# A change to a kernel

A Trainium2 kernel in raw Bass. Each change is traced through the code before it is run; then its result is given, and at the end why.

## The inputs

From the reference program:

~~~python
kernel_name = 'mk_dlrm_tower_d1_rec_r8_b9d384'
~~~

The reference program's inputs, by name, type and shape:

~~~text
dense_ctx: float32 [2048, 16]
ids: int32 [2048, 32]
tbl_0: float32 [1250, 256]
tbl_1: float32 [12500, 256]
tbl_2: float32 [1000, 256]
tbl_3: float32 [1250, 256]
tbl_4: float32 [1000, 256]
tbl_5: float32 [1000, 256]
tbl_6: float32 [1000, 256]
tbl_7: float32 [1250, 256]
tbl_8: float32 [1000, 256]
tbl_9: float32 [1000, 256]
tbl_10: float32 [1250, 256]
tbl_11: float32 [1250, 256]
tbl_12: float32 [12500, 256]
tbl_13: float32 [12500, 256]
tbl_14: float32 [1000, 256]
tbl_15: float32 [12500, 256]
tbl_16: float32 [12500, 256]
tbl_17: float32 [1250, 256]
tbl_18: float32 [1000, 256]
tbl_19: float32 [12500, 256]
tbl_20: float32 [1250, 256]
tbl_21: float32 [12500, 256]
tbl_22: float32 [12500, 256]
tbl_23: float32 [1250, 256]
tbl_24: float32 [1000, 256]
tbl_25: float32 [1250, 256]
tbl_26: float32 [1000, 256]
tbl_27: float32 [1000, 256]
tbl_28: float32 [1250, 256]
tbl_29: float32 [1000, 256]
tbl_30: float32 [1000, 256]
tbl_31: float32 [1250, 256]
W_top1: float32 [512, 512]
b_top1: float32 [512]
W_top2: float32 [512, 256]
b_top2: float32 [256]
W_top3: float32 [256, 1]
~~~

## The kernel

This version passes the check below. Lines that stand in the diff are not repeated here, as marked.

~~~python
from contextlib import ExitStack
import numpy as np
import concourse.bass as bass
import concourse.mybir as mybir
FIELDS = 32
D = 256
P = 128
BATCH = 2048
CONTEXT = 16
HALF = FIELDS // 2
PAIRS = FIELDS * (FIELDS - 1) // 2
CYCLIC = FIELDS * (HALF - 1)
# ... lines 13 to 21 stand in the diff
def pair_order():
    upper = np.zeros((FIELDS, FIELDS), np.int64)
    rows, cols = np.triu_indices(FIELDS, k=1)
    upper[rows, cols] = upper[cols, rows] = np.arange(PAIRS)
    upper = upper[np.ix_(SLOTS, SLOTS)]
    order = [upper[i, (i + k) % FIELDS] for i in range(FIELDS) for k in range(1, HALF)]
    order += [upper[i, i + HALF] for i in range(HALF)]
    order += list(range(PAIRS, PAIRS + CONTEXT))
    return np.array(order)
def dlrm_tower(nc, dense_ctx, ids, small_ids, tables, w1, b1, w2, b2, w3, out):
    fp32 = mybir.dt.float32
    fp32r = mybir.dt.float32r
    int32 = mybir.dt.int32
    ALU = mybir.AluOpType
    ACT = mybir.ActivationFunctionType
    CHUNKS = D // P
    QUADS = P // FIELDS
    GROUPS = P // QUADS
    FEATURES = PAIRS + CONTEXT
    COLS = FIELDS - 1
    KC = FEATURES // P
    M1 = HIDDEN1 // P
    ZROW = FIELDS + HALF
# ... lines 45 to 84 stand in the diff
            return ctx.enter_context(nc.sbuf_tensor(name, shape, dt))
        def psum(name, shape):
            return ctx.enter_context(nc.psum_tensor(name, shape, fp32))
# ... lines 88 to 101 stand in the diff
        w2_sb = sbuf("w2_sb", [P, M1, HIDDEN2])
        w3_sb = sbuf("w3_sb", [P, HIDDEN2])
        b1_sb = sbuf("b1_sb", [P, M1])
        b2_sb = sbuf("b2_sb", [P, HIDDEN2])
        ident = sbuf("ident", [P, P])
# ... lines 107 to 120 stand in the diff
                 w1_sb[0:SP, :, :].rearrange("p k n -> p (k n)").rearrange("p (r d) -> p r d", r=SUB)]
        square = products[:, 0:COLS * ZROW].rearrange("p (i j) -> p i j", j=ZROW)
        diagonal = products[:, :].rearrange("p (i k) -> p i k", k=ZROW + 1)
        row_ids_in = [sem(f"row_ids_in{i}") for i in range(2)]
        ids_across_in = [sem(f"ids_across_in{i}") for i in range(IDS_RING)]
        dense_in = sem("dense_in")
# ... lines 127 to 143 stand in the diff
        gram_done = sem("gram_done")
        unfolded = sem("unfolded")
        wrapped = sem("wrapped")
        picked = sem("picked")
        ft_done = sem("ft_done")
        ft_kept = sem("ft_kept")
        h1_done = sem("h1_done")
        last_h1_done = sem("last_h1_done")
        h1_kept = sem("h1_kept")
        h2_done = sem("h2_done")
        h2_kept = sem("h2_kept")
        y_done = sem("y_done")
        y_turned = sem("y_turned")
        y_kept = sem("y_kept")
# ... lines 158 to 182 stand in the diff
                    sp.wait_ge(low_ready, i - STAGES + 1)
                table = tables[i].rearrange("(p r) d -> p r d", r=SUB)
                sp.dma_start(stage[i % STAGES][0:SP_WIDE, :, :], table[0:SP_WIDE, :, :],
                             ).then_inc(stage_in[i % STAGES], 16)
                sp.dma_start(stage[i % STAGES][SP_WIDE:SP, :, :], table[SP_WIDE:SP, :, :],
                             ).then_inc(stage_in[i % STAGES], 16)
            def load_dense(t):
                if t > 0:
                    sp.wait_ge(ft_done, t)
                sp.dma_start(features[:, PAIRS:FEATURES], dense_ctx[t * P:(t + 1) * P, :]).then_inc(dense_in, 16)
            sp.dma_start(row_ids[:, 0, :], ids[:, 0, :]).then_inc(row_ids_in[0], 16)
            load_ids(0)
            load_table(0)
            load_table(1)
            sp.dma_start(row_ids[:, 1:TILES, :], ids[:, 1:TILES, :]).then_inc(row_ids_in[1], 16)
            for n in range(1, IDS_RING):
# ... lines 199 to 239 stand in the diff
                               base=0, pattern=[[-1, P]], channel_multiplier=1).then_inc(ident_ready, 1)
            pool.iota(row_numbers[:, :], pattern=[[1, SUB]], base=0,
                      channel_multiplier=SUB).then_inc(row_numbers_ready, 1)
            for n in range(len(UNITS)):
                gather(n)
# ... lines 245 to 284 stand in the diff
                    at = g % BANK_GROUPS * COLS
                    for c in range(CHUNKS):
                        for q in range(QUADS):
                            s = q * FIELDS + g
                            last = pe.matmul(gram_ps[q * FIELDS:(q + 1) * FIELDS, g // BANK_GROUPS, at:at + COLS],
                                             turned[:, c, s, :], turned[:, c, s, 0:COLS],
                                             start=(c == 0), stop=(c == CHUNKS - 1))
                if portion == PARTS - 1:
                    last.then_inc(gram_done, 1)
            def turn_features(t):
                pe.wait_ge(picked, t * PICKS + 1)
                if t > 0:
                    pe.wait_ge(y_done, t)
                for c in range(KC):
                    if c == KC - 1:
                        pe.wait_ge(picked, (t + 1) * PICKS)
                        pe.wait_ge(dense_in, (t + 1) * 16)
                    last = pe.transpose(top_ps[:, c * P:(c + 1) * P], features[:, c * P:(c + 1) * P], ident[:, :])
                last.then_inc(ft_done, 1)
            def layer1(t, m):
                if m == 0:
                    pe.wait_ge(ft_kept, t + 1)
                    if t == 0:
                        pe.wait_ge(weights_in, 16 * LOADED)
                bank = last_h1[m] if t == TILES - 1 else top_ps
                for c in range(KC):
                    last = pe.matmul(bank[:, m * P:(m + 1) * P], w1_sb[:, c, m * P:(m + 1) * P],
                                     features_t[:, c, :], start=(c == 0), stop=(c == KC - 1))
                if t == TILES - 1:
                    last.then_inc(last_h1_done, 1)
                elif m == M1 - 1:
                    last.then_inc(h1_done, 1)
            def layer2(t):
                if t < TILES - 1:
                    pe.wait_ge(h1_kept, (t + 1) * M1)
                for c in range(M1):
                    if t == TILES - 1:
                        pe.wait_ge(h1_kept, t * M1 + c + 1)
                    last = pe.matmul((last_h2 if t == TILES - 1 else top_ps)[:, 0:HIDDEN2], hidden1[:, c, :],
                                     w2_sb[:, c, :], start=(c == 0), stop=(c == M1 - 1))
                last.then_inc(h2_done, 1)
            def keep_running(times):
# ... lines 327 to 364 stand in the diff
            layer2(TILES - 1)
            pe.wait_ge(y_done, TILES)
            pe.transpose(top_ps[0:TILES, 0:P], y_sb[:, :], ident[:, :]).then_inc(y_turned, 1)
# ... lines 368 to 395 stand in the diff
                               square[:, FIELDS - HALF + 1:COLS, 0:HALF], ACT.Copy).then_inc(wrapped, 1)
                act.wait_ge(wrapped, t + 1)
                if t > 0:
                    act.wait_ge(ft_done, t)
                else:
                    act.wait_ge(low_ready, SMALL)
                cyclic = features[:, 0:CYCLIC].rearrange("p (i k) -> p i k", i=FIELDS)
                act.activation(cyclic[:, 0:COLS, :], diagonal[:, 0:COLS, 1:HALF], ACT.Copy).then_inc(picked, 1)
                act.activation(cyclic[:, COLS, :], square[:, 0:HALF - 1, COLS], ACT.Copy).then_inc(picked, 1)
                act.activation(features[:, CYCLIC:PAIRS], diagonal[:, 0:HALF, HALF], ACT.Copy).then_inc(picked, 1)
            def keep_features(t):
                act.wait_ge(ft_done, t + 1)
                if t > 0:
                    act.wait_ge(h1_done, t)
                act.activation(features_t, top_ps[:, :].rearrange("p (k s) -> p k s", k=KC),
                               ACT.Copy).then_inc(ft_kept, 1)
            def keep_hidden1(t):
                if t < TILES - 1:
                    act.wait_ge(h1_done, t + 1)
                if t == 0:
                    act.wait_ge(weights_in, 16 * LOADED)
                else:
                    act.wait_ge(h2_done, t)
                for m in range(M1):
                    if t == TILES - 1:
                        act.wait_ge(last_h1_done, m + 1)
# ... lines 422 to 472 stand in the diff
            act.wait_ge(y_turned, 1)
            act.activation(y_rows, top_ps[0:TILES, 0:P], ACT.Copy).then_inc(y_kept, 1)
# ... lines 475 to 488 stand in the diff
                    dve.wait_ge(picked, t * PICKS)
                grams = gram_ps[:, :, 0:BANK_GROUPS * COLS].rearrange("p b (g j) -> p j b g", j=COLS)
                dve.transpose(square[:, 0:COLS, 0:FIELDS], grams).then_inc(unfolded, 1)
            def last_layers(t):
                dve.wait_ge(h2_done, t + 1)
                if t == 0:
                    dve.wait_ge(weights_in, 16 * LOADED)
                else:
                    dve.wait_ge(y_done, t)
                bank = last_h2 if t == TILES - 1 else top_ps
                biased = bank[:, HIDDEN2:2 * HIDDEN2]
                dve.tensor_tensor(biased, bank[:, 0:HIDDEN2], b2_sb[:, :], ALU.add).then_inc(h2_kept, 1)
                dve.wait_ge(h2_kept, t + 1)
                dve.scalar_tensor_tensor(out=weighted, in0=biased, scalar=0.0, in1=w3_sb[:, :],
                                         op0=ALU.max, op1=ALU.mult, accum_out=y_sb[:, t:t + 1]).then_inc(y_done, 1)
            def split_low(i):
# ... lines 505 to 525 stand in the diff
def kernel(**inputs):
    import concourse.bacc as bacc
    from concourse.bass_utils import run_bass_kernel_spmd
    nc = bacc.Bacc("TRN2", target_bir_lowering=False, num_devices=1)
    laid = {name: np.ascontiguousarray(a) for name, a in inputs.items()}
    laid["W_top1"] = np.ascontiguousarray(laid["W_top1"][pair_order()])
    by_slot = laid["ids"][:, SLOTS]
    laid["small_ids"] = np.ascontiguousarray(by_slot[:, :SMALL].T)
    laid["ids"] = np.ascontiguousarray(by_slot.reshape(TILES, P, FIELDS).transpose(1, 0, 2))
    laid["b_top1"] = np.ascontiguousarray(laid["b_top1"].reshape(-1, P).T)
    arrays, aps = {}, {}
    for name, a in laid.items():
        arrays[f"in_{name}"] = a
        aps[name] = nc.dram_tensor(f"in_{name}", a.shape, mybir.dt.from_np(a.dtype), kind="ExternalInput").ap()
    out = nc.dram_tensor("out_y", (BATCH, 1), mybir.dt.float32, kind="ExternalOutput").ap()
    dlrm_tower(nc, aps["dense_ctx"], aps["ids"], aps["small_ids"], [aps[f"tbl_{f}"] for f in SLOTS],
               aps["W_top1"], aps["b_top1"], aps["W_top2"], aps["b_top2"], aps["W_top3"], out)
    r = run_bass_kernel_spmd(nc, [arrays], core_ids=[0])
    return r.results[0]["out_y"]
~~~

## The check

Each version is built for the chip and then run in the instruction-level simulator with its race detector on. The run must end, and the outputs must be finite and agree with the reference within bounds. A version can fail by a data race, a semaphore race, a deadlock, NaN or inf, wrong values, a read of memory that it has not written, or a refusal by the build. The simulator fills memory that was never written with NaN and refuses most reads of bytes that still belong to an earlier tile. The race detector takes semaphore waits and drains, with what follows from them, as order. Queue order serves between TensorE's matmuls and transposes, except in the row-tile case below; on another engine it does not order a compute instruction's write after an earlier compute instruction's read, whatever the distance. It also counts as data races, when nothing orders them, two engines on one PSUM bank and 32-partition quadrant, reads included; two matmuls from different row tiles of one tiling mode into one bank and quadrant; and two Pool instructions in which different Q7 cores both read or both write the same 16 partitions, the cores being counted from each operand's start partition. A wait on an engine's compute instruction covers its earlier compute instructions. Most reads of SBUF or PSUM bytes last written under another tensor's name are refused, padding included.

## Change 1, to the kernel above

~~~diff
--- before.py
+++ after.py
@@ -13,9 +13,7 @@
 HIDDEN1 = 512
 HIDDEN2 = 256
 SMALL_ROWS = 1000
-EVEN_FIELDS = [2, 4, 5]
-ODD_FIELDS = [6, 8, 9]
-SMALL_FIELDS = EVEN_FIELDS + ODD_FIELDS
+SMALL_FIELDS = [2, 4, 5, 6, 8, 9, 14]
 SMALL = len(SMALL_FIELDS)
 SLOTS = SMALL_FIELDS + [f for f in range(FIELDS) if f not in SMALL_FIELDS]
 TILES = BATCH // P
@@ -45,40 +43,30 @@
     SUB = 8
     SP = SMALL_ROWS // SUB
     SP_WIDE = SP // 16 * 16
-    EVENS = len(EVEN_FIELDS)
-    PAIRED = [list(range(f, min(f + 2, FIELDS))) for f in range(SMALL, FIELDS, 2)]
-    ODD_PAIRED = [list(range(f, min(f + 2, SMALL))) for f in range(EVENS, SMALL, 2)]
-    UNITS = [(0, unit) for unit in PAIRED + ODD_PAIRED]
-    BEGIN = [0, len(UNITS)]
-    for later in range(1, TILES):
-        UNITS += [(later, unit) for unit in PAIRED]
-        BEGIN.append(len(UNITS))
-    PLACES = 9
-    ACT_UNITS = [0, 2, 6, 9, 12]
-    RING = 4
-    LOOK_AFTER = [3, 7, 11]
-    SPLIT_AFTER = [1, 4, 7, 10, 13]
-    EARLY_AFTER = [3, 4, 5, 6]
-    TURN_FEATURES_AFTER = 6
-    LAYER1_AFTER = 9
+    LOOKED = [3, 5] + [SMALL] * (TILES - 2)
+    U = FIELDS // 2
+    HOMES = (SMALL + 1) // 2
+    PLACES = 8
+    ORDER_FIRST = [4, 5, 6, 7, 2, 3] + list(range(8, U)) + [1, 0]
+    ORDER = [4, 5, 6, 0, 1, 7, 2, 3] + list(range(8, U))
+    UNITS = [(tile, u) for tile in range(TILES) for u in (ORDER if tile else ORDER_FIRST)]
+    ACT_UNITS = [0, 1, 4, 6, 8, 10, 12, 14]
+    RING = 3
+    LOOK_AFTER = [4, 8, 12]
+    SPLIT_AFTER = [1, 4, 7, 10, 13, 15]
+    EARLY_AFTER = [4, 5, 6]
+    TURN_FEATURES_AFTER = 7
+    LAYER1_AFTER = 10
     PARTS = 8
     GPP = GROUPS // PARTS
     BANK_GROUPS = GROUPS // 2
     STAGES = 2
-    IDS_RING = 3
-    OUTS = 4 * CHUNKS
-    LOOKUPS, FIRST = [], {}
-    for step in range(-1, TILES):
-        FIRST[step] = len(LOOKUPS)
-        n = step + 1
-        if step == -1:
-            LOOKUPS += [(f, 0, 2) for f in range(EVENS)]
-        elif n < TILES and n % 2 == 0:
-            LOOKUPS += [(f, n, 2) for f in range(EVENS)]
-        elif n < TILES:
-            LOOKUPS += [(f, n, min(2, TILES - n)) for f in range(EVENS, SMALL)]
-    FIRST[TILES] = len(LOOKUPS)
-    PRODUCTS = CHUNKS * SUB * 2
+    IDS_RING = 4
+    HOTS = 12
+    LOOKUPS, FIRST = [], [0]
+    for tile in range(TILES):
+        LOOKUPS += [(tile, f) for f in range(LOOKED[tile])]
+        FIRST.append(len(LOOKUPS))
     ctx = ExitStack()
     with ctx:
         def sbuf(name, shape, dt=fp32):
@@ -88,14 +76,14 @@
         def sem(name):
             return ctx.enter_context(nc.semaphore(name))
         row_ids = sbuf("row_ids", [P, TILES, FIELDS], int32)
-        ids_across = sbuf("ids_across", [P, IDS_RING, 2 * P], int32)
+        ids_across = sbuf("ids_across", [P, IDS_RING, P], int32)
         row_numbers = sbuf("row_numbers", [SP, SUB], int32)
-        minus_rows = sbuf("minus_rows", [SP, SUB])
-        one_hot = [sbuf(f"one_hot{i}", [SP, SUB, 2 * P], fp32r) for i in range(2)]
+        sub_row = sbuf("sub_row", [SP, SUB])
+        one_hot = sbuf("one_hot", [SP, HOTS, P], fp32r)
         small = sbuf("small", [SP, SMALL, SUB, 2, D], fp32r)
+        home_rows = sbuf("home_rows", [P, HOMES, 2, D])
         rows = sbuf("rows", [P, PLACES, 2, D])
         turned = sbuf("turned", [P, CHUNKS, P, FIELDS])
-        ahead = sbuf("ahead", [P, SMALL, CHUNKS, 2 * P])
         products = sbuf("products", [P, COLS * (ZROW + 1)])
         area = sbuf("area", [P, SUB * D])
         w1_sb = sbuf("w1_sb", [P, KC, HIDDEN1])
@@ -107,14 +95,14 @@
         y_sb = sbuf("y_sb", [P, TILES])
         gram_ps = psum("gram_ps", [P, 2, 512])
         turn_ps = [psum(f"turn_ps{i}", [P, 512]) for i in range(RING)]
-        look_ps = psum("look_ps", [P, 512])
+        look_ps = [psum(f"look_ps{i}", [P, 2, D]) for i in range(2)]
         top_ps = psum("top_ps", [P, KC * P])
         features = area[:, 0:FEATURES]
         features_t = area[:, FEATURES:2 * FEATURES].rearrange("p (k s) -> p k s", k=KC)
         hidden1 = area[:, 2 * FEATURES:3 * FEATURES].rearrange("p (m s) -> p m s", m=M1)
-        last_h1 = [top_ps, look_ps, turn_ps[0], turn_ps[1]]
-        last_h2 = turn_ps[2]
-        spare_ps = turn_ps[3]
+        last_h1 = [top_ps, turn_ps[0], turn_ps[1], turn_ps[2]]
+        last_h2 = look_ps[0].rearrange("p k d -> p (k d)")
+        spare_ps = look_ps[1].rearrange("p k d -> p (k d)")
         weighted = area[:, 3 * FEATURES:3 * FEATURES + HIDDEN2]
         y_rows = area[0:TILES, 0:P]
         stage = [area[0:SP, :].rearrange("p (r d) -> p r d", r=SUB),
@@ -127,17 +115,16 @@
         weights_in = sem("weights_in")
         stage_in = [sem(f"stage_in{i}") for i in range(STAGES)]
         gathered = [sem(f"gathered{i}") for i in range(PLACES)]
+        home_gathered = [sem(f"home_gathered{i}") for i in range(2 * HOMES)]
         row_numbers_ready = sem("row_numbers_ready")
         ident_zero = sem("ident_zero")
         ident_ready = sem("ident_ready")
-        minus_rows_ready = sem("minus_rows_ready")
-        distance_made = sem("distance_made")
+        sub_row_ready = sem("sub_row_ready")
         high_ready = sem("high_ready")
         low_ready = sem("low_ready")
         one_hot_made = sem("one_hot_made")
+        one_hot_used = sem("one_hot_used")
         looked_up = sem("looked_up")
-        look_kept = sem("look_kept")
-        placed = sem("placed")
         turn_done = sem("turn_done")
         act_kept = sem("act_kept")
         dve_kept = sem("dve_kept")
@@ -158,25 +145,40 @@
         y_out = sem("y_out")
         PICKS = 3
         LOADED = KC + 4
+        def looked(t, f):
+            return f < LOOKED[t]
         def by_act(n):
-            return n - BEGIN[UNITS[n][0]] in ACT_UNITS
+            return n % U in ACT_UNITS
         def n_act_kept(n):
             return sum(by_act(m) for m in range(n + 1))
         def n_dve_kept(n):
             return sum(not by_act(m) for m in range(n + 1))
+        def in_ring(n):
+            return sum(u >= HOMES for _, u in UNITS[:n + 1])
+        def place_of(n):
+            return (in_ring(n) - 1) % PLACES
         def n_gathered(n):
-            return 16 * sum(len(UNITS[m][1]) for m in range(n % PLACES, n + 1, PLACES))
+            return 32 * ((in_ring(n) - 1) // PLACES + 1)
+        def last_in_place(n):
+            t, u = UNITS[n]
+            if u < HOMES:
+                return UNITS.index((t - 1, u)) if t > 0 else None
+            if in_ring(n) <= PLACES:
+                return None
+            return next(m for m in range(n) if UNITS[m][1] >= HOMES and in_ring(m) == in_ring(n) - PLACES)
+        def row_of(n, j):
+            u = UNITS[n][1]
+            return home_rows[:, u, j, :] if u < HOMES else rows[:, place_of(n), j, :]
         def n_ids(n):
             return 16 * (n // IDS_RING + 1)
         block = ctx.enter_context(nc.Block())
         @block.sync
         def _(sp):
             def load_ids(n):
-                f, t, tiles = LOOKUPS[n]
+                t, f = LOOKUPS[n]
                 if n >= IDS_RING:
-                    sp.wait_ge(one_hot_made, n - IDS_RING + 1)
-                sp.dma_start(ids_across[:, n % IDS_RING, 0:tiles * P],
-                             small_ids[f, t * P:(t + tiles) * P].partition_broadcast(P),
+                    sp.wait_ge(one_hot_made, (n - IDS_RING + 1) * SUB)
+                sp.dma_start(ids_across[:, n % IDS_RING, :], small_ids[f, t * P:(t + 1) * P].partition_broadcast(P),
                              ).then_inc(ids_across_in[n % IDS_RING], 16)
             def load_table(i):
                 if i >= STAGES:
@@ -199,41 +201,44 @@
                 load_ids(n)
             load_table(2)
             load_table(3)
-            load_ids(3)
+            load_ids(4)
             load_table(4)
+            load_ids(5)
             load_table(5)
-            load_ids(4)
+            load_ids(6)
+            load_table(6)
             sp.dma_start(w2_sb[:, :, :], w2.rearrange("(k p) n -> p k n", p=P)).then_inc(weights_in, 16)
             sp.dma_start(w3_sb[:, :], w3.rearrange("n a -> (a n)").partition_broadcast(P)).then_inc(weights_in, 16)
             sp.dma_start(b1_sb[:, :], b1).then_inc(weights_in, 16)
             sp.dma_start(b2_sb[:, :], b2.partition_broadcast(P)).then_inc(weights_in, 16)
-            load_ids(5)
             sp.wait_ge(low_ready, SMALL)
             load_dense(0)
             for c in range(KC):
                 sp.dma_start(w1_sb[:, c, :], w1[c * P:(c + 1) * P, :]).then_inc(weights_in, 16)
-            for t in range(TILES):
-                if t + 2 in FIRST:
+            for n in range(FIRST[1] + IDS_RING, FIRST[2]):
+                load_ids(n)
+            for t in range(1, TILES):
+                load_dense(t)
+                if t + 1 < TILES:
                     for n in range(FIRST[t + 1], FIRST[t + 2]):
                         load_ids(n)
-                if t + 1 < TILES:
-                    load_dense(t + 1)
             sp.wait_ge(y_kept, 1)
             sp.dma_start(out.rearrange("(t p) a -> t (p a)", p=P), y_rows).then_inc(y_out, 16)
             sp.wait_ge(y_out, 16)
         @block.gpsimd
         def _(pool):
             def gather(n):
-                t, unit = UNITS[n]
-                if n == 0 or n == BEGIN[1]:
+                t, u = UNITS[n]
+                fields = [f for f in (2 * u, 2 * u + 1) if not looked(t, f)]
+                if n == 0 or n == U:
                     pool.wait_ge(row_ids_in[t], 16)
-                if n >= PLACES:
-                    pool.wait_ge(turn_done, n - PLACES + 1)
-                for j, f in enumerate(unit):
+                if fields and last_in_place(n) is not None:
+                    pool.wait_ge(turn_done, last_in_place(n) + 1)
+                for f in fields:
                     pool.indirect_dma_start(
-                        out=rows[:, n % PLACES, j, :], out_offset=None, in_=tables[f],
+                        out=row_of(n, f % 2), out_offset=None, in_=tables[f],
                         in_offset=bass.IndirectOffsetOnAxis(ap=row_ids[:, t, f:f + 1], axis=0),
-                    ).then_inc(gathered[n % PLACES], 16)
+                    ).then_inc(home_gathered[f] if u < HOMES else gathered[place_of(n)], 16)
             pool.memset(ident[:, :], 0.0).then_inc(ident_zero, 1)
             pool.wait_ge(ident_zero, 1)
             pool.affine_select(out=ident[:, :], in_=ident[:, :], compare_op=ALU.not_equal, fill=1.0,
@@ -245,40 +250,41 @@
         @block.tensor
         def _(pe):
             def turn(n):
-                _, unit = UNITS[n]
-                pe.wait_ge(gathered[n % PLACES], n_gathered(n))
+                t, u = UNITS[n]
+                if u >= HOMES:
+                    pe.wait_ge(gathered[place_of(n)], n_gathered(n))
+                else:
+                    for f in (2 * u, 2 * u + 1):
+                        if looked(t, f):
+                            pe.wait_ge(looked_up, FIRST[t] + f + 1)
+                        else:
+                            pe.wait_ge(home_gathered[f], 16 * sum(not looked(m, f) for m in range(t + 1)))
                 if n >= RING:
                     if by_act(n - RING):
                         pe.wait_ge(act_kept, n_act_kept(n - RING))
                     else:
                         pe.wait_ge(dve_kept, n_dve_kept(n - RING))
                 for c in range(CHUNKS):
-                    for j in range(len(unit)):
-                        at = (c * len(unit) + j) * P
-                        last = pe.transpose(turn_ps[n % RING][:, at:at + P],
-                                            rows[:, n % PLACES, j, c * P:(c + 1) * P], ident[:, :])
+                    for j in range(2):
+                        at = (c * 2 + j) * P
+                        last = pe.transpose(turn_ps[n % RING][:, at:at + P], row_of(n, j)[:, c * P:(c + 1) * P],
+                                            ident[:, :])
                 last.then_inc(turn_done, 1)
-            def look_up(n, first, end):
-                f, _, tiles = LOOKUPS[n]
-                width = tiles * P
-                if first == 0:
-                    pe.wait_ge(one_hot_made, n + 1)
-                    if n < SMALL:
+            def look_up(n, subrows):
+                _, f = LOOKUPS[n]
+                for r in subrows:
+                    if r == 0 and n < FIRST[3]:
                         pe.wait_ge(low_ready, f + 1)
-                    if n > 0:
-                        pe.wait_ge(look_kept, n)
-                for k in range(first, end):
-                    c, r, part = k // (2 * SUB), k // 2 % SUB, k % 2
-                    last = pe.matmul(look_ps[:, c * width:(c + 1) * width],
-                                     small[:, f, r, part, c * P:(c + 1) * P], one_hot[n % 2][:, r, 0:width],
-                                     start=(r == 0 and part == 0), stop=(r == SUB - 1 and part == 1))
-                if end == PRODUCTS:
-                    last.then_inc(looked_up, 1)
+                    if r == 0 and n >= 2:
+                        pe.wait_ge(looked_up, n - 1)
+                    pe.wait_ge(one_hot_made, n * SUB + r + 1)
+                    pe.matmul(look_ps[n % 2][:, :, :].rearrange("p k d -> p (k d)"), one_hot[:, (n * SUB + r) % HOTS, :],
+                              small[:, f, r, :, :].rearrange("p k d -> p (k d)"),
+                              start=(r == 0), stop=(r == SUB - 1)).then_inc(one_hot_used, 1)
             def gram(t, portion):
                 if portion == 0:
-                    pe.wait_ge(act_kept, n_act_kept(BEGIN[t + 1] - 1))
-                    pe.wait_ge(dve_kept, n_dve_kept(BEGIN[t + 1] - 1))
-                    pe.wait_ge(placed, 2 * t + 1)
+                    pe.wait_ge(act_kept, n_act_kept((t + 1) * U - 1))
+                    pe.wait_ge(dve_kept, n_dve_kept((t + 1) * U - 1))
                     if t > 0:
                         pe.wait_ge(unfolded, t)
                 for g in range(portion * GPP, (portion + 1) * GPP):
@@ -327,38 +333,37 @@
                 for _ in range(times):
                     pe.matmul(spare_ps[:, :], ident[:, :], w1_sb[:, 0, :], start=True, stop=True)
             def turn_all(t):
-                for i in range(len(EARLY_AFTER), BEGIN[t + 1] - BEGIN[t]):
-                    turn(BEGIN[t] + i)
+                for i in range(len(EARLY_AFTER), U):
+                    turn(t * U + i)
                     if i == TURN_FEATURES_AFTER:
                         turn_features(t - 1)
                     if LAYER1_AFTER <= i < LAYER1_AFTER + M1:
                         layer1(t - 1, i - LAYER1_AFTER)
             def look_between(t, k):
-                made = FIRST[t + 1] - FIRST[t]
-                for n in range(made):
-                    begin, end = (n * (PARTS + 1) + made - 1) // made, ((n + 1) * (PARTS + 1) + made - 1) // made
-                    if begin <= k < end:
-                        look_up(FIRST[t] + n, PRODUCTS * (k - begin) // (end - begin),
-                                PRODUCTS * (k + 1 - begin) // (end - begin))
+                made = (FIRST[t + 1] - FIRST[t]) * SUB
+                for at in range(made * k // (PARTS + 1), made * (k + 1) // (PARTS + 1)):
+                    look_up(FIRST[t] + at // SUB, [at % SUB])
             pe.wait_ge(ident_ready, 1)
-            for i in range(BEGIN[1]):
+            for i in range(U):
                 turn(i)
                 if i in LOOK_AFTER:
-                    look_up(LOOK_AFTER.index(i), 0, PRODUCTS)
+                    look_up(LOOK_AFTER.index(i), range(SUB))
             for t in range(TILES):
                 if t > 0:
                     turn_all(t)
                 for k in range(PARTS):
-                    look_between(t, k)
+                    if t + 1 < TILES:
+                        look_between(t + 1, k)
                     gram(t, k)
                     if t > 0 and k == 0:
                         layer2(t - 1)
                     if k in EARLY_AFTER and t + 1 < TILES:
-                        turn(BEGIN[t + 1] + EARLY_AFTER.index(k))
+                        turn((t + 1) * U + EARLY_AFTER.index(k))
                     if t == TILES - 1 and k > 0:
                         keep_running(1)
-                look_between(t, PARTS)
-            keep_running(3)
+                if t + 1 < TILES:
+                    look_between(t + 1, PARTS)
+            keep_running(2)
             turn_features(TILES - 1)
             for m in range(M1):
                 layer1(TILES - 1, m)
@@ -368,28 +373,13 @@
         @block.scalar
         def _(act):
             def keep_turned(n):
-                t, unit = UNITS[n]
+                t, u = UNITS[n]
                 act.wait_ge(turn_done, n + 1)
                 if t > 0:
                     act.wait_ge(gram_done, t)
-                f = unit[0]
-                act.activation(turned[:, :, :, f:f + len(unit)],
-                               turn_ps[n % RING][:, 0:CHUNKS * len(unit) * P].rearrange(
-                                   "p (c f s) -> p c s f", c=CHUNKS, f=len(unit)), ACT.Copy).then_inc(act_kept, 1)
-            def keep_looked_up(n):
-                f, _, tiles = LOOKUPS[n]
-                act.wait_ge(looked_up, n + 1)
-                act.activation(ahead[:, f, :, 0:tiles * P],
-                               look_ps[:, 0:CHUNKS * tiles * P].rearrange("p (c s) -> p c s", c=CHUNKS),
-                               ACT.Copy).then_inc(look_kept, 1)
-            def place(t):
-                act.wait_ge(look_kept, FIRST[t])
-                if t > 0:
-                    act.wait_ge(gram_done, t)
-                both = [(slice(0, EVENS), t % 2), (slice(EVENS, SMALL), 1 - t % 2)]
-                for fs, half in both if t > 0 else both[:1]:
-                    act.activation(turned[:, :, :, fs].rearrange("p c s f -> p f c s"),
-                                   ahead[:, fs, :, half * P:(half + 1) * P], ACT.Copy).then_inc(placed, 1)
+                act.activation(turned[:, :, :, 2 * u:2 * u + 2],
+                               turn_ps[n % RING][:, :].rearrange("p (c f s) -> p c s f", c=CHUNKS, f=2),
+                               ACT.Copy).then_inc(act_kept, 1)
             def pick(t):
                 act.wait_ge(unfolded, t + 1)
                 act.activation(square[:, FIELDS - HALF + 1:COLS, FIELDS:ZROW],
@@ -422,51 +412,25 @@
                     bank = last_h1[m] if t == TILES - 1 else top_ps
                     act.activation(hidden1[:, m, :], bank[:, m * P:(m + 1) * P], ACT.Relu,
                                    bias=b1_sb[:, m:m + 1]).then_inc(h1_kept, 1)
-            def make_one_hot(n):
-                _, _, tiles = LOOKUPS[n]
-                width = tiles * P
-                act.wait_ge(ids_across_in[n % IDS_RING], n_ids(n))
-                if n >= 2:
-                    act.wait_ge(looked_up, n - 1)
-                for r in range(SUB):
-                    act.activation(one_hot[n % 2][:, r, 0:width], ids_across[0:SP, n % IDS_RING, 0:width], ACT.Abs,
-                                   bias=minus_rows[:, r:r + 1]).then_inc(distance_made, 1)
-                act.wait_ge(distance_made, (n + 1) * SUB)
-                act.activation(one_hot[n % 2][:, :, 0:width], one_hot[n % 2][:, :, 0:width], ACT.Relu,
-                               bias=1.0, scale=-1.0).then_inc(one_hot_made, 1)
             def split_high(i):
                 act.wait_ge(stage_in[i % STAGES], 32 * (i // STAGES + 1))
                 act.activation(small[:, i, :, 0, :], stage[i % STAGES], ACT.Copy).then_inc(high_ready, 1)
             split_high(0)
-            act.wait_ge(minus_rows_ready, 1)
-            make_one_hot(0)
-            for i in range(BEGIN[1]):
+            for i in range(U):
                 if i in ACT_UNITS:
                     keep_turned(i)
                 if i in SPLIT_AFTER:
                     split_high(SPLIT_AFTER.index(i) + 1)
-                if i in LOOK_AFTER:
-                    make_one_hot(LOOK_AFTER.index(i) + 1)
-                    keep_looked_up(LOOK_AFTER.index(i))
-            place(0)
-            for t in range(TILES):
-                if t > 0:
-                    for i in ACT_UNITS[:2]:
-                        keep_turned(BEGIN[t] + i)
-                    if FIRST[t] > FIRST[t - 1]:
-                        keep_looked_up(FIRST[t] - 1)
-                    pick(t - 1)
-                    keep_turned(BEGIN[t] + ACT_UNITS[2])
-                    keep_features(t - 1)
-                    place(t)
-                    for i in ACT_UNITS[3:]:
-                        keep_turned(BEGIN[t] + i)
-                    keep_hidden1(t - 1)
-                for n in range(FIRST[t], FIRST[t + 1]):
-                    if n + 1 < len(LOOKUPS):
-                        make_one_hot(n + 1)
-                    if n < FIRST[t + 1] - 1:
-                        keep_looked_up(n)
+            for t in range(1, TILES):
+                for i in ACT_UNITS[:2]:
+                    keep_turned(t * U + i)
+                pick(t - 1)
+                for i in ACT_UNITS[2:4]:
+                    keep_turned(t * U + i)
+                keep_features(t - 1)
+                for i in ACT_UNITS[4:]:
+                    keep_turned(t * U + i)
+                keep_hidden1(t - 1)
             pick(TILES - 1)
             keep_features(TILES - 1)
             keep_hidden1(TILES - 1)
@@ -475,14 +439,13 @@
         @block.vector
         def _(dve):
             def keep_turned(n):
-                t, unit = UNITS[n]
+                t, u = UNITS[n]
                 dve.wait_ge(turn_done, n + 1)
                 if t > 0:
                     dve.wait_ge(gram_done, t)
-                f = unit[0]
-                dve.tensor_copy(turned[:, :, :, f:f + len(unit)],
-                                turn_ps[n % RING][:, 0:CHUNKS * len(unit) * P].rearrange(
-                                    "p (c f s) -> p c s f", c=CHUNKS, f=len(unit))).then_inc(dve_kept, 1)
+                dve.tensor_copy(turned[:, :, :, 2 * u:2 * u + 2],
+                                turn_ps[n % RING][:, :].rearrange("p (c f s) -> p c s f", c=CHUNKS, f=2),
+                                ).then_inc(dve_kept, 1)
             def unfold(t):
                 dve.wait_ge(gram_done, t + 1)
                 if t > 0:
@@ -505,21 +468,60 @@
                 dve.wait_ge(high_ready, i + 1)
                 dve.tensor_tensor(small[:, i, :, 1, :], stage[i % STAGES], small[:, i, :, 0, :],
                                   ALU.subtract).then_inc(low_ready, 1)
+            def make_one_hot(n, subrows):
+                if n >= len(LOOKUPS):
+                    return
+                dve.wait_ge(ids_across_in[n % IDS_RING], n_ids(n))
+                for r in subrows:
+                    at = n * SUB + r
+                    if at >= HOTS:
+                        dve.wait_ge(one_hot_used, at - HOTS + 1)
+                    dve.tensor_scalar(one_hot[:, at % HOTS, :], ids_across[0:SP, n % IDS_RING, :],
+                                      sub_row[:, r:r + 1], None, ALU.is_equal).then_inc(one_hot_made, 1)
+            def add_parts(n):
+                t, f = LOOKUPS[n]
+                dve.wait_ge(one_hot_used, (n + 1) * SUB)
+                if t > 0:
+                    dve.wait_ge(turn_done, UNITS.index((t - 1, f // 2)) + 1)
+                dve.tensor_tensor(home_rows[:, f // 2, f % 2, :], look_ps[n % 2][:, 0, :], look_ps[n % 2][:, 1, :],
+                                  ALU.add).then_inc(looked_up, 1)
+            early, late = range(HOTS - SUB), range(HOTS - SUB, SUB)
             dve.wait_ge(row_numbers_ready, 1)
-            dve.tensor_scalar(minus_rows[:, :], row_numbers[:, :], -1.0, None, ALU.mult).then_inc(minus_rows_ready, 1)
+            dve.tensor_copy(sub_row[:, :], row_numbers[:, :]).then_inc(sub_row_ready, 1)
+            dve.wait_ge(sub_row_ready, 1)
+            make_one_hot(0, range(SUB))
+            make_one_hot(1, early)
             split_low(0)
-            for i in range(BEGIN[1]):
+            for i in range(U):
                 if i not in ACT_UNITS:
                     keep_turned(i)
                 if i in SPLIT_AFTER:
                     split_low(SPLIT_AFTER.index(i) + 1)
+                if i in LOOK_AFTER:
+                    n = LOOK_AFTER.index(i)
+                    make_one_hot(n + 1, late)
+                    make_one_hot(n + 2, early)
+                    add_parts(n)
             for t in range(TILES):
                 if t > 0:
                     unfold(t - 1)
-                    for n in range(BEGIN[t], BEGIN[t + 1]):
-                        if not by_act(n):
-                            keep_turned(n)
-                if t > 0:
+                    mine = [t * U + i for i in range(U) if i not in ACT_UNITS]
+                    for n in mine[:2]:
+                        keep_turned(n)
+                    add_parts(FIRST[t + 1] - 1)
+                    for n in mine[2:]:
+                        keep_turned(n)
+                    make_one_hot(FIRST[t + 1], late)
+                    make_one_hot(FIRST[t + 1] + 1, early)
+                if t + 1 < TILES:
+                    for n in range(FIRST[t + 1], FIRST[t + 2] - 1):
+                        make_one_hot(n + 1, late)
+                        if n < FIRST[t + 2] - 2:
+                            make_one_hot(n + 2, early)
+                        add_parts(n)
+                        if t > 0 and n == FIRST[t + 1]:
+                            last_layers(t - 1)
+                else:
                     last_layers(t - 1)
             unfold(TILES - 1)
             last_layers(TILES - 1)
~~~

### Trace

1. Hunks in order.
- Constants: SMALL 6→7 and SLOTS follows.
- Plan: LOOKED=[3,5,7×14], U=16, HOMES=4, PLACES=8, RING=3, IDS_RING=4, HOTS=12. LOOKUPS run per tile, with FIRST=[0,3,8,15,…,106].
- SBUF: one `one_hot` ring of 12 slots, new `home_rows`, `ahead` removed, `small` grown.
- PSUM: three turn banks, two `look_ps`; `last_h1`, `last_h2` and `spare_ps` re-aliased.
- Semaphores: `home_gathered`, `one_hot_used` and `sub_row_ready` added; `look_kept`, `placed`, `distance_made` and `minus_rows_ready` dropped.
- SP: id loads and table loads reordered.
- Pool: gathers skip looked-up fields.
- PE: look-up per subrow with one-hot stationary, then both parts summed later.
- ACT: one-hots and placing removed.
- DVE: `make_one_hot`, `add_parts` and the loops around them.

2. SBUF, in bytes per partition: row_ids 2048, ids_across 2048, row_numbers and sub_row 64, one_hot 12·128·4=6144, small 7·16384=114688, home_rows 8192, rows 16384, turned 32768, products 31·49·4=6076, area 8192, w1 8192, w2 4096, w3 1024, b1 16, b2 1024, ident 512, y_sb 64. The sum is 211532, against about 212,800 usable. It fits, with only about 1,300 bytes left. PSUM is gram 2 + turn 3 + look 2 + top 1 = 8 banks, which is all of them.

3. Operands of the look-up. `one_hot[:, slot, :]` is [125,128] fp32r, `small[:, f, r, :, :]` flattens to 512 fp32r columns, and the output is one whole 2 KiB bank. That is legal. `tensor_scalar(... sub_row[:, r:r+1], None, ALU.is_equal)` compares an int32 stream with an fp32 pointer scalar; row numbers under 1000 are exact.

4. Operands of `add_parts`: `dve.tensor_tensor(home_rows..., look_ps[n % 2][:, 0, :], look_ps[n % 2][:, 1, :], ALU.add)`. Is it legal? Both inputs are in PSUM. The Trainium skill's PSUM page allows a VectorE instruction one tensor input from PSUM, and says that a second is read as zeros with no error. On the chip the low part would therefore be lost. Whether the builder refuses this is not shown; the page names no refusal. This stays an open fault: H if the builder checks, otherwise a loss of the low fp32r part.

5. Start-up on SP and DVE. `load_ids(4)` waits one_hot_made 8, `load_ids(5)` 16, `load_ids(6)` 24. DVE makes lookup 0 whole and 1 early (subrows 0..3). At i=4 it makes 1 late and 2 early, at i=8 2 late and 3 early, at i=12 3 late and 4 early. Splits fall at i=1,4,7,10,13,15. Table 4 waits low_ready 3 (i=4), table 5 waits 4 (i=7), table 6 waits 5 (i=10) behind ids 6 (i=8). No cycle appears. `load_dense(0)` and the w1 loads wait low_ready 7, so the staging areas are free.

6. Tile 0 after the start. DVE loops n in range(FIRST[1], FIRST[2]-1) = 3..6. n=3: 4 late, 5 early. n=4: 5 late, 6 early. n=5: 6 late, 7 early. n=6: 7 late, and `if n < FIRST[t + 2] - 2` is 6<6, false, so nothing early. one_hot_made is now 64, exactly lookups 0..7. PE's lookups 3..7 wait for at most 64, so tile 1's look-ups complete.

7. Who makes the early half of lookup 8? In t=1 DVE runs `make_one_hot(FIRST[t + 1], late)`, which is lookup 8 subrows 4..7, then `make_one_hot(FIRST[t + 1] + 1, early)`, which is lookup 9 subrows 0..3. Step 6 skipped lookup 8 early, and no other call names it. Four one-hots are never written, and four increments are missing. Is the shortage made good later? The loop n=8..13 continues with 9 late, 10 early and so on, so it is not.

8. The counts in tile 1. After 8 late the count is 68, after 9 early 72. PE's `pe.wait_ge(one_hot_made, n * SUB + r + 1)` for lookup 8 wants 65..72, so all pass. Subrows 0..3 read slots 4..7, which hold lookup 6's subrows 4..7: written bytes but wrong contents. DVE's at=76 waits one_hot_used 65, which PE reaches. n=8 brings the count to 80, n=9 to 88, n=12 (13 late, 14 early) to 112. n=13 makes 14 late and skips the early: 116. `add_parts(13)` wants one_hot_used 112, which needs made 112, so it passes. SP's ids 8..14 wait for at most 88, met at n=9.

9. Could `last_layers(0)` at n=8 block first? It wants h2_done 1. PE issues layer2(0) after gram(1,0); in portion 0 the look-ups are only steps 0..5 of lookup 8. It passes.

10. Lookup 14 covers at=112..119 and wants 113..120, while made stands at 116. Its steps are 48..55 of 56: portion 7 takes 43..48, and the final `look_between(t + 1, PARTS)` takes 49..55. PE passes at=113..115 and stops at at=116, waiting for 117. gram(1,7) was issued before that, so gram_done reaches 2.

11. Does DVE deliver the 117th? It leaves t=1, enters t=2 and runs `unfold(1)`, which gram_done 2 allows. Then `for n in mine[:2]: keep_turned(n)`: the positions outside ACT_UNITS begin 2, 3. Position 2 was turned early (EARLY_AFTER has three entries, positions 0..2). Position 3 needs turn_done 2·16+4=36, and that turn lies in PE's `turn_all(2)`, after the stalled `look_between(2, PARTS)`. The next `make_one_hot` on DVE follows `mine[2:]`, so DVE waits for PE and PE waits for DVE. No other engine increments one_hot_made. This is a cycle on every schedule.

12. Remaining places. The home row of tile 1, unit 0, at position 3 waits looked_up 5, given in tile 0; unit 2 at position 6 waits 8, given by `add_parts(7)` after positions 2 and 3 are kept. `add_parts` waits for the previous tile's turn_done before overwriting a home row, and a look-up bank is reused only after `looked_up` n-1. `spare_ps` runs only in the last tile, beyond the stall. `last_h2 = look_ps[0].rearrange` is called on a handle, whose support no printed line shows.

13. Weighing. The missing early half of lookup 8 starves PE at lookup 14 and closes a cycle with DVE's `keep_turned`, certain once the kernel runs. Its wrong one-hots come earlier but cannot reach a checked output, since the run never ends. The two-PSUM-input add might be refused at build, which would come first, but the skill describes it as silent. The forecast is a deadlock, with a build refusal the main alternative.

Verdict before the run: it deadlocks (chance of passing: 3 in 100).

### Result

The version was refused by the build.

~~~text
AssertionError: tensor_tensor: in0 and in1 cannot both be in PSUM; an instruction reads at most one non-scalar input from PSUM (copy one to SBUF first)
  line 543, in kernel: dlrm_tower(nc, aps["dense_ctx"], aps["ids"], aps["small_ids"], [aps[f"tbl_{f}"] for f in SLOTS],
  line 439, in dlrm_tower: @block.vector
  line 504, in _: add_parts(n)
  line 486, in add_parts: dve.tensor_tensor(home_rows[:, f // 2, f % 2, :], look_ps[n % 2][:, 0, :], look_ps[n % 2][:, 1, :],
~~~

## Trying a fix

Step 4 found it: `tensor_tensor` in `add_parts` names `look_ps` as in0 and in1. One part must reach SBUF; `home_rows` can hold it before an ordered in-place add. Step 7's missing early half must be made where `late` begins: lookup 8's ids load only after `ft_done`.

~~~diff
--- before.py
+++ after.py
@@ -126,4 +126,5 @@
         one_hot_used = sem("one_hot_used")
         looked_up = sem("looked_up")
+        high_copied = sem("high_copied")
         turn_done = sem("turn_done")
         act_kept = sem("act_kept")
@@ -484,5 +485,8 @@
                 if t > 0:
                     dve.wait_ge(turn_done, UNITS.index((t - 1, f // 2)) + 1)
-                dve.tensor_tensor(home_rows[:, f // 2, f % 2, :], look_ps[n % 2][:, 0, :], look_ps[n % 2][:, 1, :],
+                home = home_rows[:, f // 2, f % 2, :]
+                dve.tensor_copy(home, look_ps[n % 2][:, 0, :]).then_inc(high_copied, 1)
+                dve.wait_ge(high_copied, n + 1)
+                dve.tensor_tensor(home, home, look_ps[n % 2][:, 1, :],
                                   ALU.add).then_inc(looked_up, 1)
             early, late = range(HOTS - SUB), range(HOTS - SUB, SUB)
@@ -512,5 +516,5 @@
                     for n in mine[2:]:
                         keep_turned(n)
-                    make_one_hot(FIRST[t + 1], late)
+                    make_one_hot(FIRST[t + 1], range(SUB))
                     make_one_hot(FIRST[t + 1] + 1, early)
                 if t + 1 < TILES:
~~~

The add now has one PSUM input, and `high_copied` counts one per lookup in order. No SBUF is added. Lookup 8 gets all eight subrows; with lookup 9's early half that fills `HOTS` = 12 slots, needing `one_hot_used` 64, already reached by `add_parts(7)`. `one_hot_made` then matches every wait, so the cycle opens. A race or a numeric fault that the refusal hid remains the risk, though the traced waits look complete. Chance of passing: 83 in 100.

The patched version passed the check.

The run confirms that the version builds and meets the check; it was not run on a chip. The patch cures both faults: the added wait orders a real read after write, and lookup 8 gets its missing subrows. Neither hunk was tested alone. DVE takes one more instruction and wait per lookup. Accumulating both parts on PE, as the kernel before the change did, would also serve, but gives up the single matmul per subrow.

## Why change 1 failed

The Trainium skill's PSUM page gives VectorE one tensor input from PSUM; that the builder enforces this comes from the message alone. Before the change PE accumulated both parts into `look_ps`, and ACT copied the finished sum with one input. The second fault's rule is that every one-hot a look-up waits for and reads must have a producer that can run without that wait having passed.

The build refuses this version, so no program exists and nothing reaches a chip.

The trace in hindsight. Step 4 found the line and the limit, then left the outcome open: "Whether the builder refuses this is not shown". Step 13 went wrong in ranking: it called the refusal only "the main alternative" and put a run-time cycle first. The unchecked assumption was that a limit described as silent would have no check in the builder. The operands' memories are fixed in the printed declarations, and a build refusal precedes every run-time event, so an illegal operand on an unconditional call deserved first place.

The counts in steps 6 to 11 hold on recount. That second fault was never run by itself, because the unpatched version gave no program. The patched version does not have it: `make_one_hot(FIRST[t + 1], range(SUB))` makes lookup 8 whole, and likewise the first lookup made in each later tile. The SBUF sum in step 2, 211532 bytes, also holds.

To carry over. When a change adds a VectorE instruction with two tensor inputs, look up the memory each is declared in; two in PSUM break the one-input limit, and this builder refuses it before any schedule counts.
